# A change to a kernel

A Trainium2 kernel in raw Bass. Each change is traced through the code before it is run; then its result is given, and at the end why.

## The inputs

From the reference program:

~~~python
kernel_name = 'mk_gnn_preln_d2_gnn_r8_72f52d'
~~~

The reference program's inputs, by name, type and shape:

~~~text
x: float32 [6250, 128]
src: int32 [106250]
dst: int32 [106250]
L0_gnn_W_l0: float32 [128, 128]
L0_gnn_W_r0: float32 [128, 128]
L0_gnn_b0: float32 [128]
L0_gnn_W_l1: float32 [128, 128]
L0_gnn_W_r1: float32 [128, 128]
L0_gnn_b1: float32 [128]
L1_gnn_W_interact: float32 [256, 128]
L1_gnn_b_interact: float32 [128]
L1_gnn_W_update: float32 [128, 128]
L1_gnn_b_update: float32 [128]
~~~

## The kernel

This version passes the check below. Parts that the changes do not touch are left out, as marked.

~~~python
import concourse.bass as bass
from concourse import mybir
from contextlib import ExitStack
def gnn_kernel(nc, x, src, dst, W_l0, W_r0, b0, W_l1, W_r1, b1, W_int, b_int, W_upd, b_upd, out):
    f32 = mybir.dt.float32
    i32 = mybir.dt.int32
    ALU = mybir.AluOpType
    ACT = mybir.ActivationFunctionType
    AX = mybir.AxisListType
    P = 128
    N, D = x.shape
    E = src.shape[0]
    EPS = 1e-05
    J = 4
    GE = J * P
    NG = -(-E // GE)
    HG = NG // 2
    WIN = 64
    BUCK = 64
    WIN3 = 2 * BUCK
    S1 = 4
    NB = 2 * (NG // S1 - 1)
    NTILE = NG * J
    LOW = 2048
    TRASH = -(-N // P) * P
    ROWS = TRASH + P
    NT = ROWS // P
    CT = 5
    CW = CT * P
    NC = NT // CT
    HALF = CW // 2
    MAXR = -(-(N + 1) // WIN)
# ... lines 33 to 35 left out
    HT = NTILE // 2
    PAD = N
    ctx = ExitStack()
    with ctx:
        def sb(name, shape, dt=f32):
            return ctx.enter_context(nc.sbuf_tensor(name, shape, dt))
        def sem(name):
            return ctx.enter_context(nc.semaphore(name))
        def dram(name, shape):
            return nc.dram_tensor(name, shape, f32).ap()
        h0_rows = dram("h0_rows", [ROWS, D])
# ... lines 47 to 51 left out
        hT = sb("hT", [P, ROWS])
        agg = sb("agg", [P, 2, ROWS])
# ... lines 54 to 59 left out
        base_f = sb("base_f", [P, NG])
        base_w = sb("base_w", [1, NG])
        base_i = sb("base_i", [1, NG], i32)
        span = sb("span", [1, 1])
        thr = sb("thr", [1, MAXR])
        reached = sb("reached", [1, MAXR])
        width = sb("width", [1, NG])
        rounds_e = sb("rounds_e", [1, 1], i32)
        rounds_f = sb("rounds_f", [1, 1])
        rounds_i = sb("rounds_i", [1, 1], i32)
        ident = sb("ident", [P, P])
# ... lines 71 to 74 left out
        src_b = sb("src_b", [P, NTILE])
        place = sb("place", [P, NTILE])
# ... lines 77 to 79 left out
        bfirst = sb("bfirst", [P, NG + 1])
# ... lines 81 to 89 left out
        wl = [sb("wl0", [P, D]), sb("wl1", [P, D])]
        wr = [sb("wr0", [P, D]), sb("wr1", [P, D])]
        bc = [sb("bc0", [P, 1]), sb("bc1", [P, 1])]
        w_ab = sb("w_ab", [P, 2 * D])
        w_u = sb("w_u", [P, D])
        bias = sb("bias", [P, 2, D])
# ... lines 96 to 101 left out
        hrow = sb("hrow", [P, 2, CT, D])
        mslot = sb("mslot", [P, 2, CW])
        tslot = sb("tslot", [P, 2, CW])
# ... lines 105 to 107 left out
        msg = sb("msg", [P, 2, J, D])
# ... lines 109 to 116 left out
        here, count = heres[0], counts[0]
        pnum = scratch[:, 2 * NTILE:3 * NTILE]
        ints = count.bitcast(i32)
# ... lines 120 to 122 left out
        ps = ctx.enter_context(nc.psum_tensor("ps", [P, 8, 512], f32))
        ps_f = ps[:, :, :].rearrange("p b n -> p (b n)")
# ... lines 125 to 128 left out
        s_x = sem("s_x")
        s_w = sem("s_w")
        s_diag = sem("s_diag")
        s_et = sem("s_et")
        s_dve = sem("s_dve")
# ... lines 134 to 140 stand in the diff
                "window", "idx", "onehot", "issue", "psum", "added", "done", "shift")} | {
# ... lines 142 to 154 stand in the diff
        q_scan = sem("q_scan")
        q_off = sem("q_off")
        q_step = sem("q_step")
# ... lines 158 to 162 left out
        q_sorted = sem("q_sorted")
        e_rounds = sem("e_rounds")
        e_loads = sem("e_loads")
        e_awin = [sem(f"e_awin{s}") for s in range(2)]
        e_turned = sem("e_turned")
# ... lines 168 to 173 stand in the diff
        o_sum = sem("o_sum")
        o_st = [sem(f"o_st{s}") for s in range(2)]
# ... lines 176 to 182 stand in the diff
        TAIL = E - (HG + G1) * GE
        @block.sync
        def _(sp):
# ... lines 186 to 192 left out
            for w, of in ((wl[0], W_l0), (wr[0], W_r0), (wl[1], W_l1), (wr[1], W_r1), (w_u, W_upd)):
                sp.dma_start(w[:, :], of).then_inc(s_w, 16)
            for h in range(2):
                sp.dma_start(w_ab[:, h * D:(h + 1) * D], W_int[h * D:(h + 1) * D, :]).then_inc(s_w, 16)
            for k, of in enumerate((b_int, b_upd)):
                sp.dma_start(bias[:, k, :], of.rearrange("(a n) -> a n", a=1).to_broadcast([P, D])).then_inc(s_w, 16)
# ... lines 199 to 206 stand in the diff
            sp.wait_ge(AS[0]["done"], 1)
            sp.dma_start(cnt_row.rearrange("(a n) -> a n", a=1), agg[0:1, 1, :]).then_inc(s_crow, 16)
            sp.wait_ge(s_crow, 16)
            sp.dma_start(cnt_cols[:, :], cnt_row.rearrange("(p t) -> p t", t=NT)).then_inc(s_cnt, 16)
            sp.wait_ge(s_rcnt, 1)
            sp.dma_start(cnt_row.rearrange("(p t) -> p t", t=NT), cnt_cols[:, :]).then_inc(s_rrow, 16)
            sp.wait_ge(s_rrow, 16)
            for k, (c0, c1) in enumerate(SPREAD):
                sp.dma_start(agg[:, 1, c0 * CW:c1 * CW],
                             cnt_row[c0 * CW:c1 * CW].rearrange("(a n) -> a n", a=1).to_broadcast([P, (c1 - c0) * CW])
                             ).then_inc(s_spread[k], 16)
            def store_h1(c, s):
                sp.wait_ge(LS[0]["rows"], c + 1)
                sp.dma_start(chunk_rows(h1_rows, c), hrow[:, s, :, :]).then_inc(LS[0]["st"][s], 16)
            with sp.Fori(0, NC // 2) as u:
                for s in range(2):
                    store_h1(2 * u + s, s)
            def store_ab(c, s):
                sp.wait_ge(NS[1]["a_ok"], c + 1)
                sp.dma_start(chunk_rows(a_rows, c), abslot[:, s, :, 0:D]).then_inc(NS[1]["st"][s], 16)
                sp.wait_ge(NS[1]["b_ok"], c + 1)
                sp.dma_start(chunk_rows(b_rows, c), abslot[:, s, :, D:2 * D]).then_inc(NS[1]["st"][s], 16)
# ... lines 229 to 234 left out
            rounds = sp.value_load(rounds_e[0:1, 0:1], min_val=1, max_val=MAXR)
# ... lines 236 to 250 left out
            done = (NC - 1) * CW
# ... lines 252 to 258 left out
        def _(pool):
# ... lines 260 to 285 left out
            rounds = pool.value_load(rounds_i[0:1, 0:1], min_val=1, max_val=MAXR)
            def aggregate(A, table, rounds):
                with pool.Fori(0, rounds) as r:
                    with pool.Fori(0, NG // S1) as u:
                        for s in range(S1):
                            pool.wait_ge(A["idx"], r * NG + S1 * u + s + 1)
                            pool.sem_inc(A["issue"], 1)
                            for j in range(J):
                                nc.gpsimd.indirect_dma_start(
                                    rows_g[:, s, j, :], None, table,
                                    bass.IndirectOffsetOnAxis(ap=idx1[:, s, j:j + 1], axis=0)
                                ).then_inc(A["gathered"][s], 16)
# ... lines 298 to 310 stand in the diff
            rounds = pool.value_load(rounds_e[0:1, 0:1], min_val=1, max_val=MAXR)
            aggregate(AS[2], b_rows, rounds)
        @block.scalar
        def _(act):
            act.wait_ge(s_pads, 3)
            act.dma_start(x_sb[:, 0:N // P, :], x[0:FULL, :].rearrange("(t p) f -> p t f", p=P)).then_inc(s_x, 16)
            act.dma_start(x_sb[0:LAST, N // P, :], x[FULL:N, :]).then_inc(s_x, 16)
            def norm_scale(S):
                act.wait_ge(S["var"], 1)
                nc.scalar.activation(lnw[:, 4, :], lnw[:, 3, :], ACT.Sqrt).then_inc(S["sqrt"], 1)
                act.wait_ge(S["ln"], 1)
            def norm_rows(S, c, s):
                for k in range(CT):
                    t = c * CT + k
                    last = nc.scalar.activation(
                        hrow[:, s, k, :], x_sb[:, bass.ds(t, 1), :].rearrange("p a f -> p (a f)"), ACT.Relu,
                        bias=lnw[:, 6, bass.ds(t, 1)], scale=lnw[:, 5, bass.ds(t, 1)])
                last.then_inc(S["hrows"], 1)
            norm_scale(NS[0])
            for s in range(2):
                norm_rows(NS[0], s, s)
            with act.Fori(1, NC // 2) as u:
                for s in range(2):
# ... lines 334 to 371 stand in the diff
                nc.scalar.activation(abslot[:, s, :, 0:D], ps_f[:, 2048:2048 + CW].rearrange("p (t f) -> p t f", f=D),
                                     ACT.Copy).then_inc(NS[1]["a_ok"], 1)
            for s in range(2):
                norm_rows(NS[1], s, s)
            act.wait_ge(q_sorted, 1)
# ... lines 377 to 380 left out
            with act.Fori(1, NC // 2 - 1) as u:
                for s in range(2):
                    keep_h3T(2 * u + s, s)
                    norm_rows(NS[1], 2 * u + 2 + s, s)
                    act.wait_ge(NS[1]["st"][s], 32 * u)
                    a_part(2 * u + s, s)
            for s in range(2):
                keep_h3T(NC - 2 + s, s)
                act.wait_ge(NS[1]["st"][s], 32 * (NC // 2 - 1))
                a_part(NC - 2 + s, s)
            act.wait_ge(e_rounds, 1)
            rounds = act.value_load(rounds_e[0:1, 0:1], min_val=1, max_val=MAXR)
            def turned(it, g):
                act.wait_ge(e_turned, it + 1)
# ... lines 395 to 402 stand in the diff
                messages(r * NG, 0)
                with act.Fori(0, NG // 2 - 1) as u:
                    for s in range(2):
                        it = r * NG + 2 * u + s
# ... lines 407 to 412 stand in the diff
            pe.wait_ge(s_diag, 4)
            for h in range(2):
                for a, rows in enumerate((dst_rf, src_rf)):
                    for j in range(J):
                        nc.tensor.transpose(ps[:, 2 * h + a, j * HG:(j + 1) * HG], rows[:, h, j * P:(j + 1) * P],
                                            ident[0:HG, 0:HG])
            for k in range(4):
                last = nc.tensor.matmul(ps[:, 4 + k // 2, (k % 2) * HG:(k % 2 + 1) * HG], ones[0:HG, :],
                                        diag[:, k, :], start=True, stop=True)
            last.then_inc(s_et, 1)
            def norm_transpose(S, c, s):
                pe.wait_ge(S["hrows"], c + 1)
                for k in range(CT):
                    last = nc.tensor.transpose(ps_f[:, 1024 * s + k * P:1024 * s + (k + 1) * P], hrow[:, s, k, :],
# ... lines 427 to 441 stand in the diff
                pe.wait_ge(A["gathered"][s], 16 * J * (r * (NG // S1) + u + 1))
                for j in range(J):
                    last = nc.tensor.matmul(ps[:, s, 0:WIN], rows_g[:, s, j, :], onehot[:, s, j, 0:WIN],
                                            start=j == 0, stop=j == J - 1)
                if L == 0:
                    for j in range(J):
                        last = nc.tensor.matmul(ps[:, s, WIN:2 * WIN], ones[:, :], onehot[:, s, j, 0:WIN],
                                                start=j == 0, stop=j == J - 1)
                last.then_inc(A["psum"], 1)
            def bucket_offsets(r, b, s):
                pe.wait_ge(q_scan, r * (NB + 1) + b + 1)
                total = counts[s][:, NTILE - 1:NTILE]
                nc.tensor.matmul(ps[:, 4 + s, 0:1], upper[:, :], total, start=True, stop=True)
                nc.tensor.matmul(ps[:, 4 + s, 1:2], ones[:, :], total, start=True, stop=True).then_inc(q_off, 1)
            def move_edges(tile, j):
                pe.wait_ge(q_hot, tile + 1)
                for c in range(2):
                    for h in range(2):
                        last = nc.tensor.matmul(ps[:, 4 + 2 * c + h, 0:HT], hot_l[:, j, c, :],
                                                hot_h[:, j, h * HT:(h + 1) * HT], start=False, stop=False)
                last.then_inc(q_moved, 1)
            def all_places(first):
                for b in range(4):
                    last = nc.tensor.matmul(ps[:, 4 + b, 0:HT], nought[:, 0:P], nought[:, :],
                                            start=first, stop=not first)
                return last
            for L in range(2):
# ... lines 469 to 474 stand in the diff
                        all_places(True)
                    with pe.Fori(0, NG // S1 - 1) as u:
                        for s in range(S1):
# ... lines 478 to 485 left out
                        if L == 1:
                            for j in range(J):
                                move_edges(r * NTILE + NTILE - J * (S1 - s) + j, j)
# ... lines 489 to 505 stand in the diff
                with pe.Fori(1, NC // 2) as u:
                    for s in range(2):
                        pe.wait_ge(LS[L]["rows"], 2 * u + s - 1)
                        linear(2 * u + s, s)
            def ab_products(c, s):
                pe.wait_ge(NS[1]["t_ok"], c + 1)
                for k in range(CT):
                    for h in range(2):
                        o = 2048 + 1024 * h + k * D
                        last = nc.tensor.matmul(ps_f[:, o:o + D], tslot[:, s, k * P:(k + 1) * P],
                                                w_ab[:, h * D:(h + 1) * D], start=True, stop=True)
                last.then_inc(NS[1]["ab_ps"], 1)
# ... lines 518 to 539 left out
            rounds = pe.value_load(rounds_e[0:1, 0:1], min_val=1, max_val=MAXR)
            A = AS[2]
            def turn(it, s):
                pe.wait_ge(A["onehot"], it + 1)
                for j in range(J):
                    last = nc.tensor.transpose(ps[:, s % 2, j * P:(j + 1) * P], onehot[:, s, j, :], ident[:, :])
                last.then_inc(e_turned, 1)
            def edge_sum(r, it, k, s):
# ... lines 548 to 550 left out
                for j in range(J):
                    nc.tensor.matmul(ps[:, 2 + s % 2, j * D:(j + 1) * D], ohT[:, s % 2, j * P:(j + 1) * P],
                                     awin[:, s % 2, :], start=True, stop=False)
                    last = nc.tensor.matmul(ps[:, 2 + s % 2, j * D:(j + 1) * D], ident[:, :], rows_g[:, s, j, :],
                                            start=False, stop=True)
                last.then_inc(e_sum, 1)
            def source_sum(it, s):
                pe.wait_ge(e_msg, it + 1)
                for j in range(J):
                    last = nc.tensor.matmul(ps[:, 4 + s % 2, 0:WIN3], msg[:, s % 2, j, :], onehot[:, s, j, :],
# ... lines 561 to 581 left out
            def update(c, s):
                pe.wait_ge(o_y, c + 1)
                for k in range(CT):
                    o = 2048 * s + k * P
                    last = nc.tensor.matmul(ps_f[:, o:o + P], tslot[:, s, k * P:(k + 1) * P], w_u[:, :],
# ... lines 587 to 595 left out
        def _(dve):
            steps = [0]
            def link(instruction):
                steps[0] += 1
                instruction.then_inc(s_dve, 1)
                dve.wait_ge(s_dve, steps[0])
# ... lines 602 to 621 left out
            def count_rounds(to, ready):
                link(v.tensor_scalar(reached[:, :], thr[:, :], span[:, 0:1], None, ALU.is_le))
                link(v.tensor_reduce(out=rounds_f[:, :], in_=reached[:, :], op=ALU.add, axis=AX.X))
                v.tensor_scalar(to[:, :], rounds_f[:, :], 1.0, None, ALU.add).then_inc(ready, 1)
            count_rounds(rounds_i, s_rounds)
            def tile_stats(t):
                return v.bn_stats(stats[:, bass.ds(t, 1), :].rearrange("p a k -> p (a k)"),
                                  x_sb[:, bass.ds(t, 1), :].rearrange("p a f -> p (a f)"))
            def norm_stats(S):
                def st(k):
                    return stats[:, :, k:k + 1].rearrange("p t a -> p (t a)")
                def w(k):
                    return lnw[:, k, :]
                v.tensor_tensor(out=w(0), in0=st(1), in1=st(4), op=ALU.add)
                v.tensor_tensor(out=w(1), in0=st(1), in1=st(4), op=ALU.subtract)
                link(v.tensor_tensor(out=w(2), in0=st(2), in1=st(5), op=ALU.add))
                v.tensor_scalar(w(0), w(0), 0.5, None, ALU.mult)
                v.tensor_scalar(w(2), w(2), 1.0 / D, EPS, ALU.mult, ALU.add)
                link(v.scalar_tensor_tensor(out=w(1), in0=w(1), scalar=0.25, in1=w(1), op0=ALU.mult, op1=ALU.mult))
                v.tensor_tensor(out=w(3), in0=w(2), in1=w(1), op=ALU.add).then_inc(S["var"], 1)
                dve.wait_ge(S["sqrt"], 1)
                link(v.reciprocal(w(7), w(4)))
                link(v.tensor_tensor(out=w(7), in0=w(7), in1=w(3), op=ALU.mult))
                link(v.tensor_tensor(out=w(7), in0=w(7), in1=w(4), op=ALU.add))
                link(v.tensor_scalar(w(7), w(7), 0.5, None, ALU.mult))
# ... lines 647 to 666 stand in the diff
                    link(v.tensor_tensor(out=rel_f[:, :, :], in0=dst_f[:, :, :],
                                         in1=base_f[:, :].unsqueeze(2).to_broadcast([P, NG, J]), op=ALU.subtract))
                    v.tensor_scalar(base_i[:, :], base_w[:, :], float(ROWS - win), None, ALU.min
                                    ).then_inc(A["window"], 1)
                def following(r):
                    dve.wait_ge(A["added"], r * NG + NG + 1)
                    dve.wait_ge(A["onehot"], r * NG + NG)
                    v.tensor_scalar(base_w[:, :], base_w[:, :], float(win), None, ALU.add).then_inc(A["shift"], 1)
                    v.tensor_scalar(rel_f[:, :, :], rel_f[:, :, :], float(-win), None, ALU.add
                                    ).then_inc(A["shift"], 1)
                    dve.wait_ge(A["shift"], 2 * r + 2)
# ... lines 678 to 683 stand in the diff
                        v.tensor_copy(idx1[:, s, :], src_i[:, bass.ds(g, 1), :].rearrange("p a j -> p (a j)")
                                      ).then_inc(A["idx"], 1)
                    v.tensor_tensor(out=onehot[:, s, :, 0:win],
                                    in0=iota_w[:, 0:win].unsqueeze(1).to_broadcast([P, J, win]),
                                    in1=rel_f[:, bass.ds(g, 1), :].rearrange("p a j -> p j a").to_broadcast(
                                        [P, J, win]), op=ALU.is_equal).then_inc(A["onehot"], 1)
                def add(r, g, s):
                    base = dve.value_load(base_i[0:1, bass.ds(g, 1)], min_val=0, max_val=ROWS - win)
                    dve.wait_ge(A["psum"], r * NG + g + 1)
                    dve.wait_ge(A["added"], r * NG + g + 1)
# ... lines 694 to 730 left out
            def place_bucket(r, b, slot):
                base = r * (1 + STEP * NB) + 1 + STEP * b
                start = starts[:, bass.ds(b, 1)]
                here, count = heres[slot], counts[slot]
# ... lines 735 to 746 left out
                v.tensor_tensor(out=place[:, :], in0=place[:, :], in1=count, op=ALU.add).then_inc(q_step, 1)
                count_bucket(r, b + 1, 1 - slot, base, 3)
            def hot_places(r, g):
                for j in range(J):
                    tile = J * g + j
                    dve.wait_ge(q_moved, r * NTILE + tile + 1)
                    v.tensor_scalar(hot_h[:, j, :], iota_h[:, :], src_b[:, bass.ds(tile, 1)], None, ALU.is_equal)
                    v.tensor_scalar(hot_l[:, j, 0, :], iota_l[:, :], place[:, bass.ds(tile, 1)],
                                    carry0[:, bass.ds(tile, 1)], ALU.is_equal, ALU.mult)
                    v.tensor_scalar(hot_l[:, j, 1, :], iota_l[:, :], place[:, bass.ds(tile, 1)],
                                    carry1[:, bass.ds(tile, 1)], ALU.is_equal, ALU.mult).then_inc(q_hot, 1)
# ... lines 758 to 766 stand in the diff
                        prepare(s, s)
                    if L == 0:
                        dve.wait_ge(s_order, 6)
                        places_setup(r)
                        count_bucket(r, 0, 0, r * (1 + STEP * NB), 0)
                    with dve.Fori(0, NG // S1 - 1) as u:
# ... lines 773 to 779 left out
                    for s in range(S1):
                        if L == 1:
                            hot_places(r, NG - S1 + s)
                        add(r, NG - S1 + s, s)
                    if L == 0:
# ... lines 785 to 799 stand in the diff
                        xs = x_sb[:, bass.ds(c * CT, CT), :]
                        v.tensor_tensor(out=xs, in0=xs, in1=rows, op=ALU.add).then_inc(LS[L]["rows"], 1)
                        dve.wait_ge(LS[L]["rows"], c + 1)
# ... lines 803 to 867 stand in the diff
            first()
            def keep_h3(c, s):
                dve.wait_ge(NS[1]["hrows"], c + 1)
                xs = x_sb[:, bass.ds(c * CT, CT), :]
                v.tensor_tensor(out=xs, in0=xs, in1=hrow[:, s, :, :], op=ALU.add).then_inc(NS[1]["hT_ok"], 1)
                dve.wait_ge(NS[1]["hT_ps"], c + 1)
                v.tensor_copy(tslot[:, s, :], ps_f[:, 1024 * s:1024 * s + CW]).then_inc(NS[1]["t_ok"], 1)
            def b_part(c, s):
                dve.wait_ge(NS[1]["ab_ps"], c + 1)
                v.tensor_tensor(out=abslot[:, s, :, D:2 * D],
                                in0=ps_f[:, 3072:3072 + CW].rearrange("p (t f) -> p t f", f=D),
                                in1=bias[:, 0:1, :].to_broadcast([P, CT, D]), op=ALU.add).then_inc(NS[1]["b_ok"], 1)
            for s in range(2):
                keep_h3(s, s)
            for s in range(2):
                b_part(s, s)
                dve.wait_ge(NS[1]["kept"], s + 1)
                keep_h3(2 + s, s)
            with dve.Fori(1, NC // 2 - 1) as u:
                for s in range(2):
                    dve.wait_ge(NS[1]["st"][s], 32 * u)
                    b_part(2 * u + s, s)
                    dve.wait_ge(NS[1]["kept"], 2 * u + s + 1)
                    keep_h3(2 * u + 2 + s, s)
# ... lines 892 to 898 stand in the diff
                    prepare(s, s)
                with dve.Fori(0, NG // S1 - 1) as u:
                    for s in range(S1):
                        add(r, S1 * u + s, s)
                        prepare(S1 * u + S1 + s, s)
                for s in range(S1):
# ... lines 905 to 915 stand in the diff
                                in0=ps_f[:, 2048 * s:2048 * s + CW].rearrange("p (t f) -> p t f", f=D),
                                in1=bias[:, 1:2, :].to_broadcast([P, CT, D]), op=ALU.add).then_inc(o_biased, 1)
            def residual(c, s):
                dve.wait_ge(o_biased, c + 1)
                v.scalar_tensor_tensor(out=hrow[:, s, :, :], in0=hrow[:, s, :, :], scalar=0.0,
# ... lines 921 to 941 stand in the diff
    import numpy as _np
    import concourse.bacc as _bacc
# ... lines 944 to 955 left out
~~~

## The check

Each version is built for the chip and then run in the instruction-level simulator with its race detector on. The run must end, and the outputs must be finite and agree with the reference within bounds. A version can fail by a data race, a semaphore race, a deadlock, NaN or inf, wrong values, a read of memory that it has not written, or a refusal by the build. The simulator fills memory that was never written with NaN and refuses most reads of bytes that still belong to an earlier tile.

## Change 1, to the kernel above

~~~diff
--- before.py
+++ after.py
@@ -134,7 +134,7 @@
         s_rounds = sem("s_rounds")
         def norm_sems(k):
             return {n: sem(f"norm_{n}_{k}") for n in (
-                "bnst", "var", "sqrt", "ln", "hrows", "hT_ps", "hT_ok", "kept", "t_ok", "ab_ps", "a_ok", "b_ok")} | {
+                "bnst", "var", "sqrt", "ln", "hrows", "hT_ps", "hT_ok", "kept", "t_ok", "product", "rows", "ab_ps", "a_ok", "b_ok")} | {
                 "st": [sem(f"s_st_{k}_{s}") for s in range(2)]}
         def agg_sems(k):
             return {n: sem(f"agg_{n}_{k}") for n in (
@@ -142,13 +142,14 @@
                 "gathered": [sem(f"s_gathered_{k}_{s}") for s in range(S1)]}
         def lin_sems(k):
             return {n: sem(f"lin_{n}_{k}") for n in (
-                "mean", "lin", "relu", "kept", "tr", "rows")} | {
+                "own", "own_ok", "mean", "sum", "relu", "kept", "tr", "rows")} | {
                 "st": [sem(f"s_lst_{k}_{s}") for s in range(2)]}
         NS = [norm_sems(0), norm_sems(1)]
         AS = [agg_sems(0), agg_sems(1), agg_sems(2)]
         LS = [lin_sems(0), lin_sems(1)]
         s_crow = sem("s_crow")
         s_cnt = sem("s_cnt")
+        s_first = sem("s_first")
         s_rcnt = sem("s_rcnt")
         s_rrow = sem("s_rrow")
         s_spread = [sem(f"s_spread{k}") for k in range(3)]
@@ -168,6 +169,7 @@
         e_ohT = sem("e_ohT")
         e_sum = sem("e_sum")
         e_msg = sem("e_msg")
+        e_done = sem("e_done")
         o_y = sem("o_y")
         o_lin = sem("o_lin")
         o_biased = sem("o_biased")
@@ -176,7 +178,7 @@
         block = ctx.enter_context(nc.Block())
         def chunk_rows(table, c):
             return table[bass.ds(c * CW, CW), :].rearrange("(t p) f -> p t f", p=P)
-        SPREAD = ((0, 2), (2, 4), (4, NC))
+        SPREAD = ((2, 4), (4, NC), (0, 2))
         FULL = (N // P) * P
         LAST = N - FULL
         G1 = (E - HG * GE) // GE
@@ -199,8 +201,9 @@
             sp.dma_start(bc[0][:, :], b0.rearrange("(n a) -> n a", a=1)).then_inc(s_w, 16)
             sp.dma_start(bc[1][:, :], b1.rearrange("(n a) -> n a", a=1)).then_inc(s_w, 16)
             def store_h0(c, s):
-                sp.wait_ge(NS[0]["hrows"], c + 1)
-                sp.dma_start(chunk_rows(h0_rows, c), hrow[:, s, :, :]).then_inc(NS[0]["st"][s], 16)
+                sp.wait_ge(NS[0]["rows"], c + 1)
+                sp.dma_start(chunk_rows(h0_rows, c), mslot[:, s, :].rearrange("p (t f) -> p t f", f=D)
+                             ).then_inc(NS[0]["st"][s], 16)
             with sp.Fori(0, NC // 2) as u:
                 for s in range(2):
                     store_h0(2 * u + s, s)
@@ -298,13 +301,34 @@
             for s in range(2):
                 pool.wait_ge(NS[0]["st"][s], 16 * NC // 2)
             aggregate(AS[0], h0_rows, rounds)
-            pool.wait_ge(LS[0]["mean"], NC)
+            def means(L):
+                used = LS[L]["kept" if L == 0 else "relu"]
+                def mean(c, s, count):
+                    nc.gpsimd.tensor_tensor(out=mslot[:, s, :], in0=agg[:, 0, bass.ds(c * CW, CW)], in1=count,
+                                            op=ALU.mult).then_inc(LS[L]["mean"], 1)
+                pool.wait_ge(AS[L]["done"], 1)
+                for s in range(2):
+                    if L == 0:
+                        pool.wait_ge(s_first, s + 1)
+                    mean(s, s, tslot[:, s, :] if L == 0 else agg[:, 1, s * CW:(s + 1) * CW])
+                for s in range(2):
+                    if L == 0:
+                        pool.wait_ge(s_spread[0], 16)
+                    pool.wait_ge(used, s + 1)
+                    mean(2 + s, s, agg[:, 1, (2 + s) * CW:(3 + s) * CW])
+                if L == 0:
+                    pool.wait_ge(s_spread[1], 16)
+                with pool.Fori(2, NC // 2) as u:
+                    for s in range(2):
+                        pool.wait_ge(used, 2 * u + s - 1)
+                        mean(2 * u + s, s, agg[:, 1, bass.ds((2 * u + s) * CW, CW)])
+                pool.wait_ge(LS[L]["mean"], NC)
+            means(0)
             nc.gpsimd.memset(agg[:, 0, :], 0.0).then_inc(AS[1]["added"], 1)
             for s in range(2):
                 pool.wait_ge(LS[0]["st"][s], 16 * NC // 2)
             aggregate(AS[1], h1_rows, rounds)
-            pool.wait_ge(LS[1]["mean"], NC)
-            nc.gpsimd.memset(agg[:, 0, :], 0.0).then_inc(AS[2]["added"], 1)
+            means(1)
             for s in range(2):
                 pool.wait_ge(NS[1]["st"][s], 32 * NC // 2)
             pool.wait_ge(e_rounds, 1)
@@ -334,38 +358,48 @@
                     act.wait_ge(NS[0]["st"][s], 16 * u)
                     act.wait_ge(NS[0]["hT_ps"], 2 * u + s - 1)
                     norm_rows(NS[0], 2 * u + s, s)
-            def linear(L, c, s):
-                act.wait_ge(LS[L]["lin"], c + 1)
-                nc.scalar.activation(tslot[:, s, :].rearrange("p (h n) -> p h n", h=2),
-                                     ps[:, 4 * s:4 * s + 2, 0:HALF], ACT.Relu,
-                                     bias=bc[L][:, 0:1]).then_inc(LS[L]["relu"], 1)
+            act.wait_ge(s_rounds, 1)
+            rounds = act.value_load(rounds_i[0:1, 0:1], min_val=1, max_val=MAXR)
             act.wait_ge(s_w, 16 * 11)
-            rounds = act.value_load(rounds_i[0:1, 0:1], min_val=1, max_val=MAXR)
             def indices(A, g, s):
                 nc.scalar.activation(idx1[:, s, :], src_i[:, bass.ds(g, 1), :].rearrange("p a j -> p (a j)"),
                                      ACT.Copy).then_inc(A["idx"], 1)
             for L in range(2):
                 A = AS[L]
+                def own_part(c, s):
+                    act.wait_ge(LS[L]["own"], c + 1)
+                    nc.scalar.activation(hT[:, bass.ds(c * CW, CW)].rearrange("p (h n) -> p h n", h=2),
+                                         ps[:, 4 + 2 * s:6 + 2 * s, 0:HALF], ACT.Identity,
+                                         bias=bc[L][:, 0:1]).then_inc(LS[L]["own_ok"], 1)
+                def rectify(c, s):
+                    act.wait_ge(LS[L]["sum"], c + 1)
+                    nc.scalar.activation(tslot[:, s, :], mslot[:, s, :], ACT.Relu).then_inc(LS[L]["relu"], 1)
+                    if L == 0:
+                        nc.scalar.activation(hT[:, bass.ds(c * CW, CW)], mslot[:, s, :], ACT.Relu
+                                             ).then_inc(LS[L]["kept"], 1)
+                for s in range(S1):
+                    indices(A, s, s)
+                with act.Fori(0, NC // 2) as u:
+                    for s in range(2):
+                        own_part(2 * u + s, s)
                 with act.Fori(0, rounds) as r:
-                    act.wait_ge(A["window"], r + 1)
-                    for s in range(S1):
-                        indices(A, s, s)
                     with act.Fori(0, NG // S1 - 1) as u:
                         for s in range(S1):
                             act.wait_ge(A["psum"], r * NG + S1 * u + s + 1)
                             indices(A, S1 * u + S1 + s, s)
-                for s in range(2):
-                    linear(L, s, s)
+                    for s in range(S1):
+                        act.wait_ge(A["psum"], r * NG + NG - S1 + s + 1)
+                        indices(A, s, s)
+                for s in range(2):
+                    rectify(s, s)
                 with act.Fori(1, NC // 2) as u:
                     for s in range(2):
                         act.wait_ge(LS[L]["tr"], 2 * u + s - 1)
-                        if L == 0:
-                            act.wait_ge(LS[L]["kept"], 2 * u + s - 1)
-                        linear(L, 2 * u + s, s)
+                        rectify(2 * u + s, s)
             norm_scale(NS[1])
             def keep_h3T(c, s):
                 act.wait_ge(NS[1]["t_ok"], c + 1)
-                nc.scalar.activation(agg[:, 1, bass.ds(c * CW, CW)], tslot[:, s, :], ACT.Copy
+                nc.scalar.activation(agg[:, 0, bass.ds(c * CW, CW)], tslot[:, s, :], ACT.Copy
                                      ).then_inc(NS[1]["kept"], 1)
             def a_part(c, s):
                 act.wait_ge(NS[1]["ab_ps"], c + 1)
@@ -395,8 +429,8 @@
                 nc.scalar.activation(ohT[:, g % 2, :], ps[:, g % 2, :], ACT.Copy).then_inc(e_ohT, 1)
             def messages(it, g):
                 act.wait_ge(e_sum, it + 3)
-                nc.scalar.activation(msg[:, g % 2, :, :].rearrange("p j f -> p (j f)"), ps[:, 2 + g % 2, :], ACT.Relu
-                                     ).then_inc(e_msg, 1)
+                nc.scalar.activation(msg[:, g % 2, :, :].rearrange("p j f -> p (j f)"), ps[:, 2 + g % 2, :], ACT.Relu,
+                                     scale=0.25).then_inc(e_msg, 1)
             with act.Fori(0, rounds) as r:
                 turned(r * NG, 0)
                 turned(r * NG + 1, 1)
@@ -407,6 +441,15 @@
                         turned(it + 2, s)
                         messages(it + 1, s + 1)
                 messages(r * NG + NG - 1, 1)
+            def update_input(c, s):
+                nc.scalar.activation(tslot[:, s, :], agg[:, 0, bass.ds(c * CW, CW)], ACT.Copy).then_inc(o_y, 1)
+            act.wait_ge(e_done, 1)
+            for s in range(2):
+                update_input(s, s)
+            with act.Fori(1, NC // 2) as u:
+                for s in range(2):
+                    act.wait_ge(o_lin, 2 * u + s - 1)
+                    update_input(2 * u + s, s)
         @block.tensor
         def _(pe):
             pe.wait_ge(s_const, 7)
@@ -427,15 +470,30 @@
                                                ident[:, :])
                 last.then_inc(S["hT_ps"], 1)
             pe.wait_ge(s_rounds, 1)
+            pe.wait_ge(s_w, 16 * 11)
+            def row_product(S, c, s, w):
+                pe.wait_ge(S["t_ok"], c + 1)
+                for k in range(CT):
+                    o = 2048 + 1024 * s + k * P
+                    last = nc.tensor.matmul(ps_f[:, o:o + P], tslot[:, s, k * P:(k + 1) * P], w[:, :],
+                                            start=True, stop=True)
+                last.then_inc(S["product"], 1)
             for s in range(2):
                 norm_transpose(NS[0], s, s)
-            with pe.Fori(1, NC // 2) as u:
-                for s in range(2):
-                    pe.wait_ge(NS[0]["hT_ok"], 2 * u + s - 1)
-                    norm_transpose(NS[0], 2 * u + s, s)
+            for s in range(2):
+                row_product(NS[0], s, s, wl[0])
+                norm_transpose(NS[0], 2 + s, s)
+            with pe.Fori(1, NC // 2 - 1) as u:
+                for s in range(2):
+                    pe.wait_ge(NS[0]["rows"], 2 * u + s - 1)
+                    row_product(NS[0], 2 * u + s, s, wl[0])
+                    norm_transpose(NS[0], 2 * u + 2 + s, s)
+            for s in range(2):
+                pe.wait_ge(NS[0]["rows"], NC - 3 + s)
+                row_product(NS[0], NC - 2 + s, s, wl[0])
             rounds = pe.value_load(rounds_i[0:1, 0:1], min_val=1, max_val=MAXR)
-            pe.wait_ge(NS[0]["hT_ok"], NC)
-            pe.wait_ge(s_w, 16 * 11)
+            pe.wait_ge(NS[0]["rows"], NC)
+            pe.wait_ge(NS[0]["kept"], NC)
             def group_sum(L, r, u, s):
                 A = AS[L]
                 pe.wait_ge(A["onehot"], r * NG + S1 * u + s + 1)
@@ -469,6 +527,20 @@
                 A = AS[L]
                 if L == 1:
                     pe.wait_ge(LS[0]["rows"], NC)
+                    pe.wait_ge(LS[0]["kept"], NC)
+                def own_product(c, s):
+                    for h in range(2):
+                        last = nc.tensor.matmul(ps[:, 4 + 2 * s + h, 0:HALF], wr[L][:, :],
+                                                hT[:, bass.ds(c * CW + h * HALF, HALF)], start=True, stop=True)
+                    last.then_inc(LS[L]["own"], 1)
+                for s in range(2):
+                    own_product(s, s)
+                with pe.Fori(1, NC // 2) as u:
+                    for s in range(2):
+                        pe.wait_ge(LS[L]["own_ok"], 2 * u + s - 1)
+                        own_product(2 * u + s, s)
+                pe.wait_ge(LS[L]["own_ok"], NC)
+                if L == 1:
                     pe.sem_inc(q_moved, J)
                 with pe.Fori(0, rounds) as r:
                     if L == 1:
@@ -489,17 +561,14 @@
                     if L == 1:
                         all_places(False).then_inc(q_placed, 1)
                 def linear(c, s):
-                    pe.wait_ge(LS[L]["mean"], c + 1)
-                    for h in range(2):
-                        nc.tensor.matmul(ps[:, 4 * s + h, 0:HALF], wl[L][:, :], mslot[:, s, h * HALF:(h + 1) * HALF],
-                                         start=True, stop=False)
-                        last = nc.tensor.matmul(ps[:, 4 * s + h, 0:HALF], wr[L][:, :],
-                                                hT[:, bass.ds(c * CW + h * HALF, HALF)], start=False, stop=True)
-                    last.then_inc(LS[L]["lin"], 1)
                     pe.wait_ge(LS[L]["relu"], c + 1)
                     for k in range(CT):
-                        last = nc.tensor.transpose(ps_f[:, 2048 * s + 1024 + k * P:2048 * s + 1024 + (k + 1) * P],
-                                                   tslot[:, s, k * P:(k + 1) * P], ident[:, :])
+                        o = 1024 * s + k * P
+                        columns = tslot[:, s, k * P:(k + 1) * P]
+                        if L == 0:
+                            last = nc.tensor.matmul(ps_f[:, o:o + P], columns, wl[1][:, :], start=True, stop=True)
+                        else:
+                            last = nc.tensor.transpose(ps_f[:, o:o + P], columns, ident[:, :])
                     last.then_inc(LS[L]["tr"], 1)
                 for s in range(2):
                     linear(s, s)
@@ -647,20 +716,6 @@
                 link(v.reciprocal(w(5), w(7)))
                 v.scalar_tensor_tensor(out=w(6), in0=w(0), scalar=-1.0, in1=w(5), op0=ALU.mult, op1=ALU.mult
                                        ).then_inc(S["ln"], 1)
-            dve.wait_ge(s_x, 32)
-            with dve.Fori(0, NC // 2) as u:
-                for k in range(2 * CT):
-                    last = tile_stats(2 * CT * u + k)
-                last.then_inc(NS[0]["bnst"], 1)
-            dve.wait_ge(NS[0]["bnst"], NC // 2)
-            norm_stats(NS[0])
-            def keep_T(c, s):
-                dve.wait_ge(NS[0]["hT_ps"], c + 1)
-                v.tensor_copy(hT[:, bass.ds(c * CW, CW)], ps_f[:, 1024 * s:1024 * s + CW]).then_inc(NS[0]["hT_ok"], 1)
-            with dve.Fori(0, NC // 2) as u:
-                for s in range(2):
-                    keep_T(2 * u + s, s)
-            rounds = dve.value_load(rounds_i[0:1, 0:1], min_val=1, max_val=MAXR)
             def window_steps(A, win):
                 def first():
                     v.tensor_copy(base_w[:, :], base_f[0:1, :])
@@ -678,6 +733,41 @@
                     v.tensor_scalar(base_i[:, :], base_w[:, :], float(ROWS - win), None, ALU.min
                                     ).then_inc(A["window"], 1)
                 return first, following
+            dve.wait_ge(s_rounds, 1)
+            rounds = dve.value_load(rounds_i[0:1, 0:1], min_val=1, max_val=MAXR)
+            first, following = window_steps(AS[0], WIN)
+            first()
+            dve.wait_ge(s_x, 32)
+            with dve.Fori(0, NC // 2) as u:
+                for k in range(2 * CT):
+                    last = tile_stats(2 * CT * u + k)
+                last.then_inc(NS[0]["bnst"], 1)
+            dve.wait_ge(NS[0]["bnst"], NC // 2)
+            norm_stats(NS[0])
+            def keep_T(c, s):
+                dve.wait_ge(NS[0]["hT_ps"], c + 1)
+                v.tensor_copy(tslot[:, s, :], ps_f[:, 1024 * s:1024 * s + CW]).then_inc(NS[0]["t_ok"], 1)
+                dve.wait_ge(NS[0]["t_ok"], c + 1)
+                v.tensor_copy(hT[:, bass.ds(c * CW, CW)], tslot[:, s, :]).then_inc(NS[0]["kept"], 1)
+            def keep_rows(c, s):
+                dve.wait_ge(NS[0]["product"], c + 1)
+                v.tensor_copy(mslot[:, s, :], ps_f[:, 2048 + 1024 * s:2048 + 1024 * s + CW]
+                              ).then_inc(NS[0]["rows"], 1)
+            for s in range(2):
+                keep_T(s, s)
+            for s in range(2):
+                keep_rows(s, s)
+                dve.wait_ge(NS[0]["kept"], s + 1)
+                keep_T(2 + s, s)
+            with dve.Fori(1, NC // 2 - 1) as u:
+                for s in range(2):
+                    dve.wait_ge(NS[0]["st"][s], 16 * u)
+                    keep_rows(2 * u + s, s)
+                    dve.wait_ge(NS[0]["kept"], 2 * u + s + 1)
+                    keep_T(2 * u + 2 + s, s)
+            for s in range(2):
+                dve.wait_ge(NS[0]["st"][s], 16 * (NC // 2 - 1))
+                keep_rows(NC - 2 + s, s)
             def group_steps(A, win, halves, bank, with_indices=False):
                 def prepare(g, s):
                     if with_indices:
@@ -758,9 +848,13 @@
             for L in range(2):
                 A = AS[L]
                 halves = 2 if L == 0 else 1
-                first, following = window_steps(A, WIN)
                 prepare, add = group_steps(A, WIN, halves, lambda s: s)
-                first()
+                if L == 1:
+                    link(v.tensor_copy(ints, place[:, :]))
+                    link(v.tensor_scalar(here.bitcast(i32), ints, P.bit_length() - 1, None, ALU.arith_shift_right))
+                    v.tensor_copy(src_b[:, :], here.bitcast(i32))
+                    link(v.tensor_scalar(ints, ints, P - 1, None, ALU.bitwise_and))
+                    link(v.tensor_copy(place[:, :], ints))
                 with dve.Fori(0, rounds) as r:
                     dve.wait_ge(A["window"], r + 1)
                     for s in range(S1):
@@ -785,15 +879,13 @@
                         dve.wait_ge(q_scan, (r + 1) * (NB + 1))
                     following(r)
                 dve.wait_ge(A["added"], rounds * NG + 1)
-                def mean(c, s):
-                    v.tensor_tensor(out=mslot[:, s, :], in0=agg[:, 0, bass.ds(c * CW, CW)],
-                                    in1=agg[:, 1, bass.ds(c * CW, CW)], op=ALU.mult).then_inc(LS[L]["mean"], 1)
+                def total(c, s):
+                    dve.wait_ge(LS[L]["mean"], c + 1)
+                    v.tensor_tensor(out=mslot[:, s, :], in0=mslot[:, s, :], in1=hT[:, bass.ds(c * CW, CW)],
+                                    op=ALU.add).then_inc(LS[L]["sum"], 1)
                 def finish(c, s):
-                    if L == 0:
-                        dve.wait_ge(LS[L]["relu"], c + 1)
-                        v.tensor_copy(hT[:, bass.ds(c * CW, CW)], tslot[:, s, :]).then_inc(LS[L]["kept"], 1)
                     dve.wait_ge(LS[L]["tr"], c + 1)
-                    rows = ps_f[:, 2048 * s + 1024:2048 * s + 1024 + CW].rearrange("p (t f) -> p t f", f=D)
+                    rows = ps_f[:, 1024 * s:1024 * s + CW].rearrange("p (t f) -> p t f", f=D)
                     if L == 0:
                         v.tensor_copy(hrow[:, s, :, :], rows).then_inc(LS[L]["rows"], 1)
                     else:
@@ -803,65 +895,65 @@
                         for k in range(CT):
                             last = tile_stats(c * CT + k)
                         last.then_inc(NS[1]["bnst"], 1)
+                def first_reciprocals(c):
+                    link(v.tensor_scalar(tslot[:, c, :], agg[:, 1, c * CW:(c + 1) * CW], 1.0, None, ALU.max))
+                    v.reciprocal(tslot[:, c, :], tslot[:, c, :]).then_inc(s_first, 1)
+                nc.vector.sem_inc(A["done"], 1)
+                dve.wait_ge(LS[L]["own_ok"], NC)
                 if L == 0:
-                    nc.vector.sem_inc(A["done"], 1)
-                    link(v.tensor_copy(ints, place[:, :]))
-                    link(v.tensor_scalar(here.bitcast(i32), ints, P.bit_length() - 1, None, ALU.arith_shift_right))
+                    first_reciprocals(0)
                     dve.wait_ge(s_cnt, 16)
                     link(v.tensor_scalar(cnt_cols[:, :], cnt_cols[:, :], 1.0, None, ALU.max))
                     v.reciprocal(cnt_cols[:, :], cnt_cols[:, :]).then_inc(s_rcnt, 1)
-                    v.tensor_copy(src_b[:, :], here.bitcast(i32))
-                    link(v.tensor_scalar(ints, ints, P - 1, None, ALU.bitwise_and))
-                    link(v.tensor_copy(place[:, :], ints))
-                    dve.wait_ge(s_spread[0], 16)
-                    mean(0, 0)
-                    mean(1, 1)
+                    total(0, 0)
+                    first_reciprocals(1)
+                    finish(0, 0)
+                    total(1, 1)
+                    total(2, 0)
+                    finish(1, 1)
+                    total(3, 1)
+                    first, following = window_steps(AS[1], WIN)
+                    first()
                 else:
-                    mean(0, 0)
                     dve.wait_ge(q_placed, rounds)
                     v.tensor_copy(carry0[:, :].rearrange("p (h n) -> p h n", h=2), ps[:, 4:6, 0:HT])
                     link(v.tensor_copy(carry1[:, :].rearrange("p (h n) -> p h n", h=2), ps[:, 6:8, 0:HT]))
-                    mean(1, 1)
+                    total(0, 0)
+                    total(1, 1)
                     link(v.tensor_copy(ints, carry1[:, :]))
                     link(v.tensor_scalar(here.bitcast(i32), ints, 3, None, ALU.bitwise_and))
+                    finish(0, 0)
+                    total(2, 0)
                     link(v.tensor_copy(pnum, here.bitcast(i32)))
+                    dve.wait_ge(A["idx"], rounds * NG + S1)
                     link(v.scalar_tensor_tensor(out=src_l, in0=pnum, scalar=float(LOW), in1=carry0[:, :],
                                                 op0=ALU.mult, op1=ALU.add))
-                if L == 0:
-                    for s in range(2):
-                        dve.wait_ge(NS[0]["st"][s], 16 * NC // 2)
-                    dve.wait_ge(s_spread[1], 16)
-                finish(0, 0)
-                mean(2, 0)
-                if L == 1:
+                    finish(1, 1)
+                    total(3, 1)
                     link(v.tensor_scalar(here.bitcast(i32), ints, 2, None, ALU.arith_shift_right))
                     link(v.tensor_copy(pnum, here.bitcast(i32)))
                     v.scalar_tensor_tensor(out=dst_l, in0=bucket[:, :], scalar=float(BUCK), in1=pnum,
                                            op0=ALU.mult, op1=ALU.add).then_inc(q_sorted, 1)
-                finish(1, 1)
-                mean(3, 1)
-                if L == 0:
-                    dve.wait_ge(s_spread[2], 16)
-                else:
-                    v.memset(bfirst[:, NG:NG + 1], float(PAD // BUCK))
-                    link(v.tensor_scalar(base_f[:, :], bfirst[:, 0:NG], float(BUCK), None, ALU.mult))
-                    link(v.tensor_tensor(out=width[:, :], in0=bfirst[0:1, 1:NG + 1], in1=bfirst[0:1, 0:NG],
-                                         op=ALU.subtract))
-                    link(v.tensor_reduce(out=span[:, :], in_=width[:, :], op=ALU.max, axis=AX.X))
-                    link(v.tensor_scalar(span[:, :], span[:, :], float(BUCK * WIN // WIN3), None, ALU.mult))
-                    count_rounds(rounds_e, e_rounds)
                 with dve.Fori(1, NC // 2 - 1) as u:
                     for s in range(2):
                         if L == 0:
                             dve.wait_ge(LS[L]["st"][s], 16 * u)
                         finish(2 * u + s, s)
-                        mean(2 * u + 2 + s, s)
+                        total(2 * u + 2 + s, s)
                 for s in range(2):
                     if L == 0:
                         dve.wait_ge(LS[L]["st"][s], 16 * (NC // 2 - 1))
                     finish(NC - 2 + s, s)
             dve.wait_ge(NS[1]["bnst"], NC)
             norm_stats(NS[1])
+            v.memset(bfirst[:, NG:NG + 1], float(PAD // BUCK))
+            link(v.tensor_scalar(base_f[:, :], bfirst[:, 0:NG], float(BUCK), None, ALU.mult))
+            link(v.tensor_tensor(out=width[:, :], in0=bfirst[0:1, 1:NG + 1], in1=bfirst[0:1, 0:NG],
+                                 op=ALU.subtract))
+            link(v.tensor_reduce(out=span[:, :], in_=width[:, :], op=ALU.max, axis=AX.X))
+            link(v.tensor_scalar(span[:, :], span[:, :], float(BUCK * WIN // WIN3), None, ALU.mult))
+            count_rounds(rounds_e, e_rounds)
+            dve.wait_ge(q_sorted, 1)
             A = AS[2]
             first, following = window_steps(A, WIN3)
             prepare, add = group_steps(A, WIN3, 1, lambda s: 4 + s % 2, True)
@@ -892,7 +984,10 @@
             for s in range(2):
                 dve.wait_ge(NS[1]["st"][s], 32 * (NC // 2 - 1))
                 b_part(NC - 2 + s, s)
+            dve.wait_ge(e_rounds, 1)
             rounds = dve.value_load(rounds_e[0:1, 0:1], min_val=1, max_val=MAXR)
+            dve.wait_ge(NS[1]["kept"], NC)
+            nc.vector.sem_inc(A["added"], 1)
             with dve.Fori(0, rounds) as r:
                 dve.wait_ge(A["window"], r + 1)
                 for s in range(S1):
@@ -905,11 +1000,7 @@
                     add(r, NG - S1 + s, s)
                 following(r)
             dve.wait_ge(A["added"], rounds * NG + 1)
-            dve.wait_ge(NS[1]["kept"], NC)
-            def update_input(c, s):
-                v.scalar_tensor_tensor(out=tslot[:, s, :], in0=agg[:, 0, bass.ds(c * CW, CW)], scalar=0.25,
-                                       in1=agg[:, 1, bass.ds(c * CW, CW)], op0=ALU.mult, op1=ALU.add
-                                       ).then_inc(o_y, 1)
+            nc.vector.sem_inc(e_done, 1)
             def biased(c, s):
                 dve.wait_ge(o_lin, c + 1)
                 v.tensor_tensor(out=hrow[:, s, :, :],
@@ -921,21 +1012,13 @@
                                        in1=x_sb[:, bass.ds(c * CT, CT), :], op0=ALU.max, op1=ALU.add
                                        ).then_inc(o_sum, 1)
             for s in range(2):
-                update_input(s, s)
-            for s in range(2):
                 biased(s, s)
-                update_input(2 + s, s)
                 residual(s, s)
-            with dve.Fori(1, NC // 2 - 1) as u:
+            with dve.Fori(1, NC // 2) as u:
                 for s in range(2):
                     dve.wait_ge(o_st[s], 16 * u)
                     biased(2 * u + s, s)
-                    update_input(2 * u + 2 + s, s)
                     residual(2 * u + s, s)
-            for s in range(2):
-                dve.wait_ge(o_st[s], 16 * (NC // 2 - 1))
-                biased(NC - 2 + s, s)
-                residual(NC - 2 + s, s)
 _INS = ['x', 'src', 'dst', 'L0_gnn_W_l0', 'L0_gnn_W_r0', 'L0_gnn_b0', 'L0_gnn_W_l1', 'L0_gnn_W_r1', 'L0_gnn_b1',
         'L1_gnn_W_interact', 'L1_gnn_b_interact', 'L1_gnn_W_update', 'L1_gnn_b_update']
 def kernel(**inputs):
~~~

### Trace

1. Hunks in order.
 - Semaphores: adds `product`, `rows` (norm), `own`, `own_ok`, `sum` (linear), `s_first`, `e_done`; drops `lin`. About ten more in total.
 - `SPREAD` becomes `((2, 4), (4, NC), (0, 2))`.
 - SP `store_h0`: source becomes `mslot`, gated by `NS[0]["rows"]`.
 - Pool: `means(L)` writes `mslot`; the AS[2] memset is gone.
 - Scalar: indices run ahead; `own_part`, `rectify`, `update_input` are new; `keep_h3T` writes `agg[:, 0]`; messages are scaled by 0.25.
 - PE: `row_product` (banks 4-7), `own_product` (banks 4-7), `linear` in banks 0-3.
 - DVE: `first` moves early; `keep_T`, `keep_rows`, `total`, `first_reciprocals`; several waits are removed, `s_spread[2]` among them; the span code moves later.

2. Semaphore space. The net change is 4 + 4 + 2 = 10 names. The printed families come to well over a hundred, of the 256 on the core, of which some are reserved. Nothing here passes the limit.

3. Does the new algebra hold? The stored rows are `tslot.T @ wl[0]`, that is h W_l, and aggregation then sums projected rows. The mean is `agg * reciprocal`, and `total` adds `hT`, which `own_part` has overwritten with W_r.T h + b. Mean and projection commute, so values agree. For L=0, `linear` projects the rectified columns by `wl[1]`, giving the layer-1 rows. The 0.25 moves inside Relu, which is legal for a positive factor.

4. Can the prologue deadlock? PE: transposes 0 and 1, `row_product` 0, transpose 2. Transpose 2 needs hrows 3; the scalar engine waits st[0] >= 16, which needs rows >= 1, from `keep_rows(0,0)`, which needs product 1, already issued. Chunk 3 needs st[1] >= 16, from rows 2 and product 2, issued before transpose 3. At u=1, chunk 4 needs st[0] >= 32, from rows 3, which needs product 3; PE gets there with rows >= 1. The tail waits rows >= NC-3+s for chunk NC-2+s. The chain moves throughout.

5. Slots in the prologue. `keep_rows(2,0)` overwrites `mslot[0]` after `dve.wait_ge(NS[0]["st"][s], 16 * u)` with u=1, when store 0 has landed. `keep_T(2,0)` overwrites `tslot[0]` after product 1 and kept 1. Transposes use columns 0..639 and 1024..1663 (banks 0-1 and 2-3); products use 2048.. and 3072.. (banks 4-5 and 6-7). Transpose 2 follows `t_ok` 1, and product 2 follows rows 1.

6. Own parts. `own_product(c)` reads only chunk c of `hT`; `own_part` overwrites that chunk after `own` reaches c+1. Banks 4-7 are reused after `own_ok` >= 2u+s-1 and released by `pe.wait_ge(LS[L]["own_ok"], NC)` before bucket offsets or `all_places(True)`. For L=1, PE first waits `rows` NC and `kept` NC.

7. Indices. Each layer yields S1 + rounds*(NG-S1) + rounds*S1 = rounds*NG + S1 increments, and Pool waits at most rounds*NG. A slot is rewritten only after its group's `psum`, which follows its gathers. The rewrite of `src_l` waits `A["idx"] >= rounds*NG + S1`. The first write of `src_i` is in lines left out; no claim is made about it.

8. Means and `mslot`. Pool writes `mslot[0]` (chunk 0), DVE adds in place, the scalar engine reads it, and `kept` 1 (L=0) or `relu` 1 (L=1) lets Pool write chunk 2. Pool waited for all h0 stores before aggregating. Operands are SBUF only, so Pool may take them.

9. Count row `agg[:, 1, :]` in L=0: who reads chunks 0 and 1 raw, and who overwrites them? DVE order:
 - `first_reciprocals(0)` reads `agg[:, 1, 0:CW]`;
 - `dve.wait_ge(s_cnt, 16)`, the maximum, then `v.reciprocal(cnt_cols...).then_inc(s_rcnt, 1)`;
 - `total(0, 0)`, which waits `LS[0]["mean"] >= 1`, a Pool multiply;
 - `first_reciprocals(1)`, which reads `agg[:, 1, CW:2 * CW]`, columns 640..1279.
 SP order: `sp.wait_ge(s_rcnt, 1)`, store to `cnt_row`, `sp.wait_ge(s_rrow, 16)`, then three spread DMAs with no wait between them. The third, (0, 2), writes `agg[:, 1, 0:1280]`.

10. Is there an order between that read and that write? The read of 640..1279 comes after the `s_rcnt` increment on DVE, and SP waits for nothing later. The increment covers only the chunk 0 read. `s_first` reaching 2 would mark the chunk 1 read done, but only Pool waits on it. Placing (0, 2) last in the list gives time only: the Trainium skill's DMA page says DMAs through the same engine are not ordered in completion and that the completion semaphore is the ordering available. No edge exists in either direction, so columns 640..1279 are read and written unordered. Should the write land first, max(reciprocal, 1) would be 1 and chunk 1 would hold sums instead of means.

11. The other end of the same DMA: who waits `s_spread[2]`? No printed line waits on it: the removed DVE line that waited for the (0, 2) spread, then `dve.wait_ge(s_spread[0], 16)`, has no printed replacement. Pool in L=0 waits `s_spread[0]` and `s_spread[1]` only, for chunks 2 and up. In L=1, `mean(s, s, agg[:, 1, s * CW:(s + 1) * CW])` waits `AS[1]["done"]`, which comes from DVE adds; no printed link leads back to the third spread. The long aggregation makes a stale value unlikely, but the read is also unordered with the DMA write.

12. Remaining places. `keep_h3T` writes `agg[:, 0]` after L=1 means are consumed, and DVE raises AS[2] `added` after `kept` NC, so the missing memset is replaced by h3. `update_input` waits `e_done`, then `o_lin >= 2u+s-1` before reusing `tslot`. The `src_b`/`place` conversion moves ahead of L=1's `hot_places`, its first printed reader there.

13. Weighing. Flow, banks and algebra look sound on the printed lines. The count row has two unordered pairs around the (0, 2) spread DMA: DVE's chunk 1 read in `first_reciprocals(1)` and Pool's L=1 reads. The DVE pair is met first and exists on every schedule as a missing edge, while wrong numbers would need the DMA to win. The forecast is that the race detector reports a data race on `agg[:, 1, :]`.

Verdict before the run: it fails with a data race (chance of passing: 14 in 100).

### Result

The version failed with a data race.

~~~text
RaceCondition: Single-core race (core 0)
WRITE(agg) without proper synchronization with prior op READ(agg) which is DVE instruction #1371, but this WRITE is only synchronized with DVE instructions through #1369. The current op is SDMA packets on HWDGE queue of SP (qSPDynamicHW) engines 0,1,2,3,4,5,6,7,8,9,10,11,12,13,14,15 (#32 on engine 0).
Prior Instruction I-3611 : DVE TensorScalarPtr out=[dt.float32@tslot_set+640:[[1280, 128], [1, 640]]] in=[dt.float32@agg_set+7040:[[12800, 128], [1, 640]], 1] op0=AluOpType.max reverse0=False op1=AluOpType.bypass reverse1=False apply_transpose=False is_tensor_scalar_addr=False is_scalar_tensor_tensor=False is_tensor_tensor_scan=False negate_second_output=False  update:S[s_dve]++1
Current Instruction I-108 :  SP DMACopy out=[dt.float32@agg_set+6400:[[12800, 128], [1, 1280]]] in=[dt.float32@cnt_row_set:[[0, 128], [1, 1280]]] queue=qSPDynamicHW mode=Copy oob_is_err=True cce_op=AluOpType.bypass single_packet=False ant_dge_precooked=True  update:S[s_spread2]+=16
~~~

## Trying a fix

Step 10 found this: I-3611 is the `ALU.max` in `first_reciprocals(1)`, reading 640 elements at 7040; I-108 writes 1280 from 6400, signalling `s_spread2`. SP must wait for `s_first` at 2 before that DMA. Step 11's Pool reads need `s_spread[2]` at 16.

~~~diff
--- before.py
+++ after.py
@@ -216,4 +216,6 @@
             sp.wait_ge(s_rrow, 16)
             for k, (c0, c1) in enumerate(SPREAD):
+                if c0 == 0:
+                    sp.wait_ge(s_first, 2)
                 sp.dma_start(agg[:, 1, c0 * CW:c1 * CW],
                              cnt_row[c0 * CW:c1 * CW].rearrange("(a n) -> a n", a=1).to_broadcast([P, (c1 - c0) * CW])
@@ -308,4 +310,6 @@
                                             op=ALU.mult).then_inc(LS[L]["mean"], 1)
                 pool.wait_ge(AS[L]["done"], 1)
+                if L == 1:
+                    pool.wait_ge(s_spread[2], 16)
                 for s in range(2):
                     if L == 0:
~~~

`s_first` reaches 2 only after both chunk reads, and Pool's layer 1 reads now follow the DMA's completion. No cycle appears: DVE reaches the second increment through Pool's chunk 0 mean, which needs no spread, and the two other spreads are issued before the new SP wait. The remaining risk is a hidden race, such as the early `indices` reads of `src_i`, whose producer is left out. A pass is more likely than not. Chance of passing: 77 in 100.

The patched version passed the check.

The run confirms that both waits build and pass together; no run tested the `s_spread[2]` wait alone, and the patched version was not run on a chip. The patch cures the fault and keeps the change. It gives up the overlap of the `(0, 2)` spread with `total(0, 0)` and `first_reciprocals(1)`, and SP's `store_h1` now stands behind that wait, though its own first wait, for `LS[0]["rows"]` at 1, is met only by `finish(0, 0)`, which DVE runs after `first_reciprocals(1)` in any case. The risk named for `indices` did not show.

## Why change 1 failed

The rule, from the code and the message, is that a wait on a semaphore orders only what came before the increment, on the engine that makes it or through that engine's own earlier waits.

In the first passing kernel the `(0, 2)` spread was safe: once the layer's adds were done, DVE read those columns only after `s_spread[0]`, so it took no raw count from them.

A chip has no such order either, and the Trainium skill's overview calls unsynchronised access a real hazard. Were the write first, chunk 1 would keep sums instead of means; the `cnt_row` store, which SP waits out before the spreads, makes that unlikely, and it was not run.

The trace in hindsight. The forecast was right. Steps 9 and 10 decided it, and both hold: they placed the chunk 1 read after the `s_rcnt` increment and noted that only Pool waited on `s_first`.

Step 11 named a second missing edge: no printed wait on `s_spread[2]` before Pool's L=1 reads. The patched version has that wait under `L == 1`. The failing run stopped at the first pair, so no run showed the second. Step 11 also passed over one printed path: Pool waits for all `store_h1` DMAs through `LS[0]["st"]` before it gathers for L=1, and those DMAs follow the spreads on SP's queue. On the chip a DMA's completion increment from an SDMA engine lands only after every earlier write from that engine, so where those stores use all 16 engines, as the spread does, they may already give the order. Whether the second wait was needed stays open. Step 7 left the first write of `src_i` open, on lines left out; the patched version passed with that part unchanged.

To carry over. When a change adds a late read of a buffer that a DMA later overwrites, check that the DMA's issuer waits, directly or through another engine, for the increment of that read or of a later compute instruction on the same engine (a later `sem_inc` counts only behind a wait or an explicit drain that covers the read), and that where a wait on the DMA's completion is removed, the next reader is still ordered after that completion.
